# A change to a kernel

A Trainium2 kernel in Tile for eight cores. Each change is traced through the code before it is run; then its result is given, and at the end why.

## The inputs

From the reference program:

~~~python
kernel_name = 'mk_adj_resnorm_d4_adj_512_b93380'
~~~

The reference program's inputs, by name, type and shape, before any split over the cores:

~~~text
x: bfloat16 [2708, 512]
adj: bfloat16 [2708, 2708]
L0_gnn_W: bfloat16 [512, 512]
L0_gnn_b: bfloat16 [512]
L1_gnn_W_Q: bfloat16 [512, 512]
L1_gnn_W_K: bfloat16 [512, 512]
L1_gnn_W_V: bfloat16 [512, 512]
L2_gnn_Wq: bfloat16 [512, 512]
L2_gnn_bq: bfloat16 [512]
L2_gnn_Wk: bfloat16 [512, 512]
L2_gnn_bk: bfloat16 [512]
L2_gnn_Wv: bfloat16 [512, 512]
L2_gnn_bv: bfloat16 [512]
L3_gnn_W: bfloat16 [512, 512]
L3_gnn_b: bfloat16 [512]
~~~

## The kernel

This version passes the check below.

~~~python
import math
from concourse import mybir
import concourse.bass as bass
from concourse.libnrt import PhysicalAddress
from concourse.masks import make_identity
from concourse.replica_groups import get_dma_mask_from_physical, logical_to_physical_core_id
F32 = mybir.dt.float32
BF = mybir.dt.bfloat16
HF = mybir.dt.float16
ALU = mybir.AluOpType
ACTF = mybir.ActivationFunctionType
AX = mybir.AxisListType
N = 2708
D = 512
R = 8
L = 339
W = (128, 128, 83)
O = (0, 128, 256)
T = 3
W2 = W[2]
W2L = N - (R - 1) * L - O[2]
REM = N - 2 * R * 128
KU = (R, R, -(-REM // 128))
KT = sum(KU)
KBASE = (0, R, 2 * R)
KL = REM - (KU[2] - 1) * 128
PAD = KT * 128 - N
CB = (0, R * 128, 2 * R * 128)
CW = (R * 128, R * 128, REM)
SL = D // R
ISQ = 1.0 / math.sqrt(D)
GROUPS = [list(range(8))]
MESH = ("core_a", "core_b", "hbm")
def input_shard_spec():
    return {
        "L0_gnn_W": (MESH, None),
        "L1_gnn_W_K": (MESH, None),
        "L2_gnn_Wk": (None, MESH),
        "L2_gnn_Wv": (MESH, None),
    }
def kernel(tc, ins, outs):
    nc = tc.nc
    adj, x, out = ins["adj"], ins["x"], outs[0]
    pid = nc.sync.partition_id()
    with (
        tc.sbuf_pool(name="cst", bufs=1) as cst,
        tc.sbuf_pool(name="big", bufs=1) as big,
        tc.sbuf_pool(name="wk", bufs=3) as wk,
        tc.tile_pool(name="dram", bufs=1, space=bass.MemoryType.DRAM) as dram,
        tc.psum_pool(name="tp", bufs=2) as tpp,
        tc.psum_pool(name="acc", bufs=2) as accp,
        tc.psum_pool(name="sps", bufs=4) as sp,
        tc.manual_schedule(),
    ):
        nc.scalar.preload_act_table_set("natural_log_exp_and_others")
        def load_w(key, name, tag, eng=nc.sync):
            pool, bufs = (big, 3) if tag == "PT" else (cst, 1)
            w = pool.tile([128, 4, D], BF, name=name, tag=tag, bufs=bufs)
            eng.dma_start(out=w[:], in_=ins[key].rearrange("(c p) d -> p c d", p=128))
            return w
        def load_s(eng, key, name):
            w = cst.tile([SL, D], BF, name=name)
            eng.dma_start(out=w[:], in_=ins[key][:, :])
            return w
        X = [big.tile([128, KU[u], D], BF, name=f"X{u}", tag=f"V{u}") for u in range(T)]
        xr = x[0:R * L - L, :].rearrange("(r l) d -> l r d", l=L)
        wks = load_s(nc.scalar, "L1_gnn_W_K", "wks")
        wq = cst.tile([128, 4, D], BF, name="wq", tag="r0")
        def load_wq(h, eng):
            d = slice(h * 256, h * 256 + 256)
            eng.dma_start(out=wq[:, :, d], in_=ins["L1_gnn_W_Q"].rearrange("(c p) d -> p c d", p=128)[:, :, d])
        load_wq(0, nc.scalar)
        A = big.tile([128, T, N], BF, name="A")
        row0 = pid * L
        HALF = 4 * L
        for n0, n1 in ((0, HALF), (HALF, N)):
            nc.sync.dma_start(out=A[:, 0, n0:n1], in_=adj[bass.ds(row0, 128), n0:n1])
        nc.sync.dma_start(out=A[:, 1, :], in_=adj[bass.ds(row0 + O[1], 128), :])
        row4 = nc.s_assert_within(row0 + (O[2] + W2L) - 4 * (pid // 7), 0, N - (W2 - W2L),
                                  skip_runtime_bounds_check_because="core 7 is moved back by 4 rows")
        def load_a2():
            nc.sync.dma_start(out=A[0:W2L, 2, :], in_=adj[bass.ds(row0 + O[2], W2L), :])
            nc.sync.dma_start(out=A[W2L:W2, 2, :], in_=adj[bass.ds(row4, W2 - W2L), :])
        def load_x(u, r0, r1, eng=nc.sync):
            n = min(r1, 7)
            eng.dma_start(out=X[u][:, r0:n, :], in_=xr[O[u]:O[u] + 128, r0:n, :])
            if r1 == R:
                b = 7 * L + O[u]
                eng.dma_start(out=X[u][:, 7, :], in_=x[b:b + 128, :])
        load_x(0, 0, 2)
        nc.vector.memset(X[2][:, KU[2] - 1, :], 0.0)
        xl = big.tile([128, T, D], BF, name="xl")
        bb = cst.tile([128, 3, D], BF, name="bb")
        def behind(ap):
            gate = dram.tile([1, 1], F32, name="gate")
            nc.sync.dma_start(out=gate[:], in_=ap)
        def load_x2():
            for r in range(R):
                src, n, dst = r * L + O[2], (W2L if r == R - 1 else W2), r * W2
                while n:
                    k, p = divmod(dst, 128)
                    m = min(n, 128 - p)
                    nc.sync.dma_start(out=X[2][p:p + m, k, :], in_=x[src:src + m, :])
                    src, dst, n = src + m, dst + m, n - m
        def load_rest():
            nc.sync.dma_start(out=xl[:, 0:2, :], in_=x[bass.ds(row0, 256), :].rearrange("(t p) d -> p t d", p=128))
            nc.sync.dma_start(out=xl[0:W2L, 2, :], in_=x[bass.ds(row0 + O[2], W2L), :])
            nc.sync.dma_start(out=xl[W2L:W2, 2, :], in_=x[bass.ds(row4, W2 - W2L), :])
            for i, key in enumerate(("L0_gnn_b", "L2_gnn_bv", "L3_gnn_b")):
                nc.sync.dma_start(out=bb[:, i, :], in_=ins[key].rearrange("(o d) -> o d", o=1).to_broadcast([128, D]))
        idb = cst.tile([128, 128], BF, name="idb")
        make_identity(nc, idb[:])
        idh = cst.tile([128, 128], HF, name="idh")
        nc.gpsimd.tensor_copy(idh[:], idb[:])
        idf = cst.tile([128, 128], F32, name="idf")
        nc.gpsimd.tensor_copy(idf[:], idb[:])
        ones = cst.tile([1, 128], BF, name="ones")
        nc.vector.memset(ones[:], 1.0)
        onesf = cst.tile([128, 1], F32, name="onesf")
        nc.vector.memset(onesf[:], 1.0)
        onesg = cst.tile([1, 128], F32, name="onesg")
        nc.vector.memset(onesg[:], 1.0)
        eps = cst.tile([128, 2], F32, name="eps")
        nc.vector.memset(eps[:, 0:1], 1e-5)
        nc.vector.memset(eps[:, 1:2], 1e-8)
        w0t = cst.tile([128, 4, SL], BF, name="w0t")
        pack1 = cst.tile([128, 2 * SL + 1], F32, name="pack1")
        pack = cst.tile([128, 8, SL], BF, name="pack")
        dg = cst.tile([128, T, 3], F32, name="dg")
        dgs = cst.tile([128, 1], F32, name="dgs")
        nc.vector.memset(dg[:], 1.0)
        def spread(dst, src, pattern):
            with tc.collective(replica_groups=GROUPS, shared_outs=[dst], sems=1) as cc:
                inc = cc.remote_dma_broadcast_einops(dst, src, remote_sem=cc.sems[0], repeat=pattern)
                cc.wait_inc(cc.sems[0], inc, acquire=[dst])
        dve, act = nc.vector.tensor_copy, nc.scalar.copy
        Ar = big.tile([128, T, REM + PAD], BF, name="Ar")
        nc.vector.memset(Ar[:, :, REM:REM + PAD], 0.0)
        AT = big.tile([128, KT, L], BF, name="AT")
        SPLIT = (2108, N, 1000)
        def degree(t):
            w = W[t]
            junk = wk.tile([128, N + PAD], BF, name="junk", tag="Pt", bufs=2)
            n, n0 = SPLIT[t], HALF if t == 0 else 0
            for i, (a, b) in enumerate(((n0, n), (0, n0))[::-1] if n0 else ((0, n),)):
                nc.vector.tensor_scalar(out=junk[0:w, a:b], in0=A[0:w, t, a:b], scalar1=1.0, scalar2=0.0, op0=ALU.mult,
                                        op1=ALU.add, accum_out=dg[0:w, t, 2 * i:2 * i + 1])
            if n < N:
                nc.scalar.activation(junk[0:w, n:N], A[0:w, t, n:N], ACTF.Copy, accum_out=dg[0:w, t, 1:2])
        def inv_sqrt_degree(t):
            if t == 0:
                nc.vector.tensor_reduce(out=dgs[:], in_=dg[:, 0, :], op=ALU.add, axis=AX.X)
            elif SPLIT[t] < N:
                nc.vector.tensor_tensor(out=dg[:, t, 0:1], in0=dg[:, t, 0:1], in1=dg[:, t, 1:2], op=ALU.add)
            nc.scalar.activation(lnd[:, t:t + 1], dg[:, t, 0:1] if t else dgs[:], ACTF.Ln, bias=eps[:, 1:2])
            nc.scalar.activation(dis[:, t:t + 1], lnd[:, t:t + 1], ACTF.Exp, scale=-0.5)
        def pack_rest(t):
            w = W[t]
            nc.gpsimd.tensor_copy(Ar[0:w, t, 0:7 * W2].rearrange("p (r f) -> p r f", r=7),
                                  A[0:w, t, 0:7 * L].rearrange("p (r l) -> p r l", r=7)[:, :, O[2]:L])
            nc.gpsimd.tensor_copy(Ar[0:w, t, 7 * W2:REM], A[0:w, t, 7 * L + O[2]:N])
        def transpose_a(t, u, cp, pool=tpp):
            w = W[t]
            ps = pool.tile([128, R, 128], BF, name="tpA", tag={tpp: "tp", sp: "s", accp: "acc"}[pool])
            for j in range(KU[u]):
                src = A[0:w, t, j * L + O[u]:j * L + O[u] + 128] if u < 2 else Ar[0:w, t, j * 128:j * 128 + 128]
                nc.tensor.transpose(ps[:, j, 0:w], src, idb[0:w, 0:w])
            cp(AT[:, KBASE[u]:KBASE[u] + KU[u], O[t]:O[t] + w], ps[:, 0:KU[u], 0:w])
        def transpose_s(src, dst):
            ps = accp.tile([128, 4, SL], BF, name="tpS", tag="acc")
            for c in range(4):
                nc.tensor.transpose(ps[:, c, :], src[:, c * 128:(c + 1) * 128], idb[0:SL, 0:SL])
            nc.scalar.copy(dst, ps[:])
        wqt = big.tile([128, 4, D], BF, name="wqt", tag="PT", bufs=3)
        qs = cst.tile([128, 4], F32, name="qs")
        def transpose_q(c):
            ps = accp.tile([128, D], BF, name="tpW", tag="acc")
            for r in range(4):
                nc.tensor.transpose(ps[:, r * 128:(r + 1) * 128], wq[:, r, c * 128:(c + 1) * 128], idb[:])
            nc.scalar.activation(wqt[:, c, :], ps[:], ACTF.Copy, accum_out=qs[:, c:c + 1])
        dis = cst.tile([128, T], F32, name="dis")
        lnd = cst.tile([128, T], F32, name="lnd")
        disg = [cst.tile([128, R, 1], F32, name=f"disg{u}") for u in range(2)]
        disd = dram.tile([R, W2], F32, name="disd")
        disr = cst.tile([128, KU[2]], F32, name="disr")
        w0g = cst.tile([128, R, 4, SL], BF, name="w0g", tag="G2")
        wkt = cst.tile([128, 4, SL], BF, name="wkt")
        qb = wk.tile([128, 4, 128], BF, name="qb", tag="vl")
        g = {}
        def g1_mean():
            nc.gpsimd.tensor_scalar(out=qs[:], in0=qs[:], scalar1=-1.0 / D, scalar2=None, op0=ALU.mult)
            for c in range(4):
                nc.gpsimd.tensor_scalar(out=qb[:, c, :], in0=idb[:], scalar1=0.0, scalar2=qs[:, c:c + 1],
                                        op0=ALU.mult, op1=ALU.add)
        def g1_product():
            g["p"] = accp.tile([128, 4, SL], F32, name="gps", tag="acc")
            for m in range(4):
                for c in range(4):
                    nc.tensor.matmul(g["p"][:, m, :], lhsT=wqt[:, c, m * 128:(m + 1) * 128], rhs=wkt[:, c, :],
                                     start=(c == 0), stop=False)
                for c in range(4):
                    nc.tensor.matmul(g["p"][:, m, :], lhsT=qb[:, c, :], rhs=wkt[:, c, :], start=False, stop=(c == 3))
        def scale_x(k0, k1):
            for k in range(k0, k1):
                u = 0 if k < R else 1 if k < 2 * R else 2
                j, m = k - KBASE[u], KL if k == KT - 1 else 128
                s = disg[u][0:m, j, :] if u < 2 else disr[0:m, j:j + 1]
                nc.vector.tensor_scalar(out=X[u][0:m, j, :], in0=X[u][0:m, j, :], scalar1=s, scalar2=None,
                                        op0=ALU.mult)
        def xk(k, c):
            u = 0 if k < R else 1 if k < 2 * R else 2
            return X[u][:, k - KBASE[u], c * 128:(c + 1) * 128]
        with tc.collective(replica_groups=GROUPS, shared_outs=[disg[0][:], disg[1][:], disd[:]], sems=3) as cc:
            def send_dis(t):
                if t < 2:
                    return cc.remote_dma_broadcast_einops(disg[t][:], dis[:, t:t + 1], remote_sem=cc.sems[t],
                                                          repeat="R p f -> S p R f")
                return cc.remote_dma_broadcast_einops(disd[:], dis[0:W2, 2:3], remote_sem=cc.sems[2],
                                                      repeat="R p f -> S R (p f)")
            transpose_s(wks, wkt[:])
            transpose_q(0)
            transpose_q(1)
            degree(0)
            inv_sqrt_degree(0)
            pack_rest(0)
            inc0 = send_dis(0)
            cc.wait_inc(cc.sems[0], inc0, acquire=[disg[0][:]])
            behind(dis[0:1, 0:1])
            load_x(0, 2, 4)
            load_x(0, 4, 8)
            load_a2()
            w0s = load_s(nc.sync, "L0_gnn_W", "w0s")
            load_wq(1, nc.sync)
            transpose_a(0, 0, dve)
            transpose_a(0, 1, act)
            transpose_a(0, 2, act, sp)
            degree(1)
            inv_sqrt_degree(1)
            pack_rest(1)
            inc1 = send_dis(1)
            cc.wait_inc(cc.sems[1], inc1, acquire=[disg[1][:]])
            behind(dis[0:1, 1:2])
            load_x(1, 0, 4)
            load_x(1, 4, 8)
            load_x2()
            transpose_a(1, 0, dve, sp)
            transpose_a(1, 1, act)
            transpose_a(1, 2, act)
            scale_x(0, 8)
            degree(2)
            inv_sqrt_degree(2)
            pack_rest(2)
            inc2 = send_dis(2)
            cc.wait_inc(cc.sems[2], inc2, acquire=[disd[:]])
        dflat = disd[:, :].rearrange("r p -> (r p)")
        def load_dis():
            nc.sync.dma_start(out=disr[:, 0:KU[2] - 1],
                                in_=dflat[0:(KU[2] - 1) * 128].rearrange("(k p) -> p k", p=128))
            nc.sync.dma_start(out=disr[0:KL, KU[2] - 1:KU[2]],
                                in_=dflat[(KU[2] - 1) * 128:REM].rearrange("(p k) -> p k", k=1))
        gm = cst.tile([128, 2], F32, name="gm")
        gx = cst.tile([1, 1], F32, name="gx")
        pack1g = cst.tile([128, R, 2 * SL + 1], F32, name="pack1g")
        def g1_absmax():
            nc.vector.tensor_reduce(out=gm[:, 0:1], in_=g["p"][:], op=ALU.max, axis=AX.XY, apply_absolute_value=True)
        def g1_max():
            g["m"] = accp.tile([128, 128], F32, name="mps", tag="acc")
            nc.tensor.matmul(g["m"][0:1, :], lhsT=gm[:, 0:1], rhs=idf[:], start=True, stop=True)
            nc.vector.tensor_reduce(out=gx[:], in_=g["m"][0:1, :], op=ALU.max, axis=AX.X)
            nc.vector.tensor_scalar(out=gx[:], in0=gx[:], scalar1=1e-30, scalar2=None, op0=ALU.max)
        def g1_scale():
            mps = g["m"]
            nc.tensor.matmul(mps[:, 0:1], lhsT=onesg[:], rhs=gx[:], start=True, stop=True)
            nc.vector.reciprocal(gm[:, 1:2], mps[:, 0:1])
            nc.vector.tensor_copy(pack1[:, 2 * SL:2 * SL + 1], mps[:, 0:1])
            nc.vector.tensor_scalar(out=pack1[:, 0:2 * SL].bitcast(HF),
                                    in0=g["p"][:].rearrange("p c f -> p (c f)"),
                                    scalar1=gm[:, 1:2], scalar2=None, op0=ALU.mult)
            with tc.collective(replica_groups=GROUPS, shared_outs=[w0g[:], pack1g[:]], sems=2) as cc:
                inc = cc.remote_dma_broadcast_einops(w0g[:], w0t[:], remote_sem=cc.sems[0],
                                                     repeat="R p c f -> S p R c f")
                inc2 = cc.remote_dma_broadcast_einops(pack1g[:], pack1[:], remote_sem=cc.sems[1],
                                                      repeat="R p f -> S p R f")
                cc.wait_inc(cc.sems[0], inc, acquire=[w0g[:]])
                cc.wait_inc(cc.sems[1], inc2, acquire=[pack1g[:]])
        hps = [sp.tile([128, 256], F32, name="hps", tag="s") for c in range(4)]
        def hidden(k0, k1):
            for k in range(k0, k1):
                for c in range(4):
                    nc.tensor.matmul(hps[c][:], lhsT=xk(k, c), rhs=AT[:, k, 0:256],
                                     start=(k == 0), stop=(k == KT - 1))
        load_dis()
        load_rest()
        def load_rest2():
            behind(pack1[0:1, 0:1])
            for name, load in (("wv", lambda: load_w("L1_gnn_W_V", "wv", "r2")),
                               ("wvs", lambda: load_s(nc.sync, "L2_gnn_Wv", "wvs")),
                               ("w2q", lambda: load_w("L2_gnn_Wq", "w2q", "PT"))):
                late[name] = load()
            nc.sync.dma_start(out=wk2s[:], in_=ins["L2_gnn_Wk"].rearrange("(c p) s -> p c s", p=128))
            nc.sync.dma_start(out=bq4[:], in_=ins["L2_gnn_bq"].rearrange("(c p) -> c p", p=128))
        late = {}
        wk2s = cst.tile([128, 4, SL], BF, name="wk2s")
        bq4 = cst.tile([4, 128], BF, name="bq4")
        hidden(0, 6)
        transpose_a(2, 0, dve, accp)
        transpose_a(2, 1, act)
        hidden(6, 7)
        transpose_s(w0s, w0t[:])
        transpose_a(2, 2, dve)
        hidden(7, 8)
        transpose_q(2)
        transpose_q(3)
        g1_mean()
        scale_x(8, 12)
        hidden(8, 11)
        scale_x(12, 16)
        g1_product()
        g1_absmax()
        hidden(11, 13)
        g1_max()
        scale_x(16, 18)
        hidden(13, 15)
        g1_scale()
        load_rest2()
        scale_x(18, KT)
        hidden(15, KT)
        res = {}
        for t in range(T):
            r = wk.tile([128, D], F32, name="res")
            nc.gpsimd.tensor_tensor(out=r[0:W[t], :], in0=xl[0:W[t], t, :], in1=bb[0:W[t], 0, :], op=ALU.add)
            res[0, t] = r
        h0 = big.tile([128, 4, L], BF, name="h0")
        for c in range(4):
            (dve, act)[c % 2](h0[:, c, 0:256], hps[c][:])
        G1 = cst.tile([128, 4, R, SL], HF, name="G1")
        smax = cst.tile([128, 2], F32, name="smax")
        ratio = cst.tile([128, R], F32, name="ratio")
        srs = pack1g[:, :, 2 * SL:2 * SL + 1]
        sc1 = cst.tile([128, 1], F32, name="sc1")
        nsc1 = cst.tile([128, 1], F32, name="nsc1")
        def g1_unpack():
            nc.vector.tensor_reduce(out=smax[:, 0:1], in_=srs, op=ALU.max, axis=AX.XY)
            nc.vector.tensor_scalar(out=sc1[:], in0=smax[:, 0:1], scalar1=ISQ, scalar2=None, op0=ALU.mult)
            nc.vector.tensor_scalar(out=nsc1[:], in0=smax[:, 0:1], scalar1=-ISQ, scalar2=None, op0=ALU.mult)
            nc.vector.reciprocal(smax[:, 1:2], smax[:, 0:1])
            nc.vector.tensor_scalar(out=ratio[:].unsqueeze(2), in0=srs, scalar1=smax[:, 1:2], scalar2=None, op0=ALU.mult)
            for r in range(R):
                part = pack1g[:, r, 0:2 * SL].bitcast(HF).rearrange("p (c f) -> p c f", c=4)
                if r % 2:
                    nc.scalar.activation(G1[:, :, r, :], part, ACTF.Copy, scale=ratio[:, r:r + 1])
                else:
                    nc.vector.tensor_scalar(out=G1[:, :, r, :], in0=part, scalar1=ratio[:, r:r + 1], scalar2=None,
                                            op0=ALU.mult)
        def layernorm(xp, t, odt, name, ebias=None, st=None):
            w = W[t]
            mv = wk.tile([128, 2], F32, name="mv")
            rs = wk.tile([128, 2], F32, name="rs")
            if st is None:
                st = wk.tile([128, 1, 6], F32, name="st")
                nc.vector.bn_stats(out=st[0:w, 0, :], in_=xp[0:w, :])
            nc.vector.bn_aggr(out=mv[0:w, :], in_=st[0:w, :, :].rearrange("p a b -> p (a b)"))
            nc.scalar.activation(rs[0:w, 0:1], mv[0:w, 1:2], ACTF.Ln,
                                 bias=eps[0:w, 0:1] if ebias is None else ebias)
            nc.scalar.activation(rs[0:w, 1:2], rs[0:w, 0:1], ACTF.Exp, scale=-0.5)
            def end():
                xn = wk.tile([128, D], odt, name=name, tag="x", bufs=6)
                nc.vector.tensor_scalar(out=xn[0:w, :], in0=xp[0:w, :], scalar1=mv[0:w, 0:1], scalar2=rs[0:w, 1:2],
                                        op0=ALU.subtract, op1=ALU.mult)
                return xn
            return end
        xs = {1: {}, 2: {}, 3: {}}
        hts = {1: {}, 2: {}, 3: {}}
        def transpose_x(layer, t):
            w = W[t]
            wp = w + w % 2
            ps = tpp.tile([128, 4, wp], HF, name="tpX", tag="tp")
            for c in range(4):
                nc.tensor.transpose(ps[:, c, 0:w], xs[layer][t][0:w, c * 128:(c + 1) * 128], idh[0:w, 0:w])
            ht = wk.tile([128, 4, w], HF, name="ht", tag=f"ht{t}", bufs=2)
            nc.scalar.copy(ht[:], ps[:, :, 0:w])
            hts[layer][t] = ht
        def project(ht, t, w):
            ps = sp.tile([128, D], F32, name="pj", tag="s")
            for c in range(4):
                nc.tensor.matmul(ps[0:W[t], :], lhsT=ht[:, c, :], rhs=w(c), start=(c == 0), stop=(c == 3))
            return ps
        Hs, Vs, tts, vls = {}, {}, {}, {}
        def send_h(layer, u):
            if u < 2:
                H = big.tile([128, R, 4, W[u]], HF, name=f"H{layer}{u}", tag=f"H{u}")
                spread(H[:], hts[layer][u][:], "R p c f -> S p R c f")
                Hs[layer, u] = H[:].rearrange("p r c f -> p c r f")
            else:
                H = big.tile([128, 4, R, W2], HF, name=f"H{layer}{u}", tag=f"H{u}")
                spread(H[:], hts[layer][u][:], "R p c f -> S p c R f")
                Hs[layer, u] = H[:]
        def send_v(layer, u):
            if layer not in Vs:
                Vs[layer] = [big.tile([128, KU[i], D], BF, name=f"V{layer}{i}", tag=f"{'H' if layer == 3 else 'V'}{i}")
                             for i in range(T)]
            V, vl = Vs[layer], vls[layer, u]
            if u < 2:
                spread(V[u][:], vl[:], "R p f -> S p R f")
                return
            nc.vector.memset(V[2][:, KU[2] - 1, :], 0.0)
            vd = dram.tile([R * W2, D], BF, name="vd")
            spread(vd[:], vl[0:W2, :], "R p f -> S (R p) f")
            n = (KU[2] - 1) * 128
            nc.sync.dma_start(out=V[2][:, 0:KU[2] - 1, :], in_=vd[0:n, :].rearrange("(k p) d -> p k d", p=128))
            nc.sync.dma_start(out=V[2][0:KL, KU[2] - 1, :], in_=vd[n:REM, :])
        G2 = cst.tile([128, 4, R, SL], BF, name="G2")
        crl = cst.tile([1, SL], F32, name="crl")
        crow = cst.tile([128, 4], F32, name="crow")
        crd = dram.tile([R, SL], F32, name="crd")
        packg = cst.tile([128, R, 8, SL], BF, name="packg")
        def left(layer, t):
            w, ht = W[t], hts[layer][t]
            ps = accp.tile([128, 4, w], F32, name="tt", tag="acc")
            for c in range(4):
                for k in range(4):
                    gk = (G1 if layer == 1 else G2)[:, k, 2 * c:2 * c + 2, :]
                    nc.tensor.matmul(ps[:, c, :], lhsT=gk, rhs=ht[:, k, :], start=(k == 0), stop=(k == 3))
            tt = wk.tile([128, 4, w], HF if layer == 1 else BF, name="tt", tag=f"tt{t}", bufs=1)
            if layer == 1:
                act(tt[:], ps[:])
            else:
                for c in range(4):
                    nc.scalar.activation(tt[:, c, :], ps[:, c, :], ACTF.Identity, bias=crow[:, c:c + 1], scale=ISQ / 2)
            tts[layer, t] = tt
        def values(layer, t):
            w = W[t]
            ps = project(hts[layer][t], t, (lambda c: late["wv"][:, c, :]) if layer == 1 else (lambda c: packg[:, :, c, :]))
            vl = wk.tile([128, D], BF, name="vl")
            nc.scalar.copy(vl[0:w, :], ps[0:w, :])
            vls[layer, t] = vl
        def end0(t):
            w = W[t]
            ps = sp.tile([128, D], F32, name="y0", tag="s")
            for c in range(4):
                nc.tensor.matmul(ps[0:w, :], lhsT=h0[:, c, O[t]:O[t] + w], rhs=w0g[:, :, c, :],
                                 start=(c == 0), stop=(c == 3))
            xp = wk.tile([128, D], F32, name="xp", bufs=2)
            nc.vector.scalar_tensor_tensor(out=xp[0:w, :], in0=ps[0:w, :], scalar=dis[0:w, t:t + 1],
                                           in1=res[0, t][0:w, :], op0=ALU.mult, op1=ALU.add)
            return xp
        hp2 = accp.tile([128, 4, W2], F32, name="hp2", tag="acc")
        def hidden2(c):
            for k in range(KT):
                nc.tensor.matmul(hp2[:, c, :], lhsT=xk(k, c), rhs=AT[:, k, O[2]:L],
                                 start=(k == 0), stop=(k == KT - 1))
        hidden2(0)
        g1_unpack()
        xp0 = end0(0)
        norm0 = layernorm(xp0, 0, HF, "x1")
        xp1 = end0(1)
        xs[1][0] = norm0()
        hidden2(1)
        hidden2(2)
        transpose_x(1, 0)
        send_h(1, 0)
        norm1 = layernorm(xp1, 1, HF, "x1")
        xs[1][1] = norm1()
        hidden2(3)
        act(h0[:, :, O[2]:L], hp2[:])
        left(1, 0)
        transpose_x(1, 1)
        send_h(1, 1)
        xp2 = end0(2)
        cnt = cst.tile([128, T], F32, name="cnt")
        deg1 = cst.tile([128, T], F32, name="deg1")
        dege = cst.tile([128, T], F32, name="dege")
        cnt2 = cst.tile([128, T, 2], F32, name="cnt2")
        nc.vector.memset(cnt2[:], 1.0)
        db = big.tile([128, T, D], BF, name="db", tag="xl")
        crs = {}
        def count(t):
            w = W[t]
            for h in range(2):
                junk = big.tile([128, N // 2], BF, name="S", bufs=3)
                nc.vector.tensor_scalar(out=junk[0:w, :], in0=A[0:w, t, h * N // 2:(h + 1) * N // 2], scalar1=0.0,
                                        scalar2=0.0, op0=ALU.not_equal, op1=ALU.add, accum_out=cnt2[0:w, t, h:h + 1])
        def count_end():
            nc.vector.tensor_tensor(out=cnt[:], in0=cnt2[:, :, 0], in1=cnt2[:, :, 1], op=ALU.add)
            nc.vector.tensor_scalar(out=cnt[:], in0=cnt[:], scalar1=1.0, scalar2=None, op0=ALU.max)
            nc.vector.tensor_scalar(out=deg1[:], in0=cnt[:], scalar1=1.0, scalar2=None, op0=ALU.add)
            nc.vector.tensor_tensor(out=dege[:], in0=cnt[:], in1=cnt[:], op=ALU.mult)
            nc.vector.tensor_scalar(out=dege[:], in0=dege[:], scalar1=1e-5, scalar2=None, op0=ALU.mult)
            for t in range(T):
                nc.vector.tensor_scalar(out=db[:, t, :], in0=bb[:, 2, :], scalar1=cnt[:, t:t + 1], scalar2=None,
                                        op0=ALU.mult)
        peak = cst.tile([128, T, W2], F32, name="peak")
        peakb = cst.tile([128, 128], BF, name="peakb")
        nc.vector.memset(peakb[:], 0.0)
        peakf = cst.tile([128, W2], F32, name="peakf")
        peakr = cst.tile([128, 1], F32, name="peakr")
        peakd = cst.tile([128, W2], BF, name="peakd")
        onesb = cst.tile([128, 128], BF, name="onesb")
        nc.vector.memset(onesb[:], 1.0)
        onesl = cst.tile([128, 1], BF, name="onesl")
        nc.vector.memset(onesl[:], 0.0)
        nc.vector.memset(onesl[0:KL, :], 1.0)
        def residual(layer, t):
            if layer == 2:
                r = wk.tile([128, D], F32, name="res")
                nc.gpsimd.tensor_tensor(out=r[0:W[t], :], in0=xs[2][t][0:W[t], :], in1=bb[0:W[t], 1, :], op=ALU.add)
                res[2, t] = r
            else:
                res[layer, t] = xs[layer][t]
        class Attention:
            def __init__(self, layer, groups):
                self.layer, self.groups = layer, groups
                self.Pt = [wk.tile([128, N + PAD], BF, name="Pt", bufs=2) for t in range(2)]
                for p in self.Pt:
                    nc.vector.memset(p[:, N:N + PAD], 0.0)
                self.mx = [wk.tile([128, 6], F32, name="mx") for t in range(2)]
                self.nm = [wk.tile([128, T], F32, name="nm") for t in range(2)]
                self.sm = [wk.tile([128, T], F32, name="sm") for t in range(2)]
                self.fs = [wk.tile([128, T], F32, name="f") for t in range(2)]
                self.rss = [wk.tile([128, 5], F32, name="ss") for t in range(T)]
                self.PT = {2: big.tile([128, KT, W2], BF, name="PT", bufs=3)}
                self.ST = big.tile([128, KT, W2], F32, name="ST")
                nc.vector.memset(self.ST[:, KT - 1, :], -1.0e30)
            def scores_short(self, i):
                layer, u, tt, ST = self.layer, self.groups[i], tts[self.layer, 2], self.ST
                H = Hs[layer, u].rearrange("p c r f -> p c (r f)") if u == 2 else Hs[layer, u]
                op = ALU.mult if layer == 1 else ALU.add
                for k0, k1 in ((0, 4), (4, KU[u])):
                    ps = sp.tile([128, 4, W2], F32, name="spt", tag="s")
                    for k in range(k0, k1):
                        m = KL if KBASE[u] + k == KT - 1 else 128
                        for c in range(4):
                            nodes = H[:, c, k, :] if u < 2 else H[:, c, k * 128:k * 128 + m]
                            nc.tensor.matmul(ps[0:m, k - k0, :], lhsT=nodes, rhs=tt[:, c, :], start=(c == 0),
                                             stop=(c == 3))
                    a, b = KBASE[u] + k0, KBASE[u] + k1
                    if b == KT:
                        b -= 1
                        nc.vector.tensor_tensor(out=ST[0:KL, b, :], in0=ps[0:KL, k1 - 1 - k0, :],
                                                in1=AT[0:KL, b, O[2]:L], op=op)
                    nc.vector.tensor_tensor(out=ST[:, a:b, :], in0=ps[:, 0:b - a, :], in1=AT[:, a:b, O[2]:L], op=op)
                nc.vector.tensor_reduce(out=peak[:, i, :], in_=ST[:, KBASE[u]:KBASE[u] + KU[u], :].rearrange("p k f -> p f k"),
                                        op=ALU.max, axis=AX.X)
                if i:
                    nc.vector.tensor_tensor(out=peakb[:, 0:W2] if i == T - 1 else peak[:, i, :], in0=peak[:, i, :],
                                            in1=peak[:, i - 1, :], op=ALU.max)
            def peak_rows(self):
                ps = accp.tile([128, 128], BF, name="pkt", tag="acc")
                nc.tensor.transpose(ps[:], peakb[:], idb[:])
                nc.vector.tensor_reduce(out=peakr[:], in_=ps[:], op=ALU.max, axis=AX.X)
                nc.vector.tensor_scalar(out=peakd[:], in0=idb[:, 0:W2], scalar1=peakr[:], scalar2=None, op0=ALU.mult)
            def shift_short(self):
                ps = accp.tile([128, W2], F32, name="pkb", tag="acc")
                nc.tensor.matmul(ps[:], lhsT=onesb[:], rhs=peakd[:], start=True, stop=True)
                dve(peakf[:], ps[:])
                for i, u in enumerate(self.groups):
                    part = self.ST[:, KBASE[u]:KBASE[u] + KU[u], :]
                    (nc.vector if i == 0 and self.layer == 2 else nc.gpsimd).tensor_tensor(out=part, in0=part,
                                            in1=peakf[:].unsqueeze(1).to_broadcast([128, KU[u], W2]), op=ALU.subtract)
            def exps_short(self, groups):
                for u in groups:
                    part = self.ST[:, KBASE[u]:KBASE[u] + KU[u], :]
                    nc.scalar.activation(self.PT[2][:, KBASE[u]:KBASE[u] + KU[u], :], part, ACTF.Exp,
                                         scale=sc1[:] if self.layer == 1 else 2.0)
            def scores(self, i, t, between=None):
                layer, w, u = self.layer, W[t], self.groups[i]
                H, Pt, mx, nm, sm, fs = Hs[layer, u], self.Pt[t], self.mx[t], self.nm[t], self.sm[t], self.fs[t]
                S = big.tile([128, R * 128], F32, name="S", bufs=3)
                pss = {}
                def products(g):
                    ps = pss[g] = sp.tile([128, 4, W[u]], F32, name="sps", tag="s")
                    for c in range(4):
                        nc.tensor.matmul(ps[0:w, :, :], lhsT=tts[layer, t][:, c, :], rhs=H[:, c, 4 * g:4 * g + 4, :],
                                         start=(c == 0), stop=(c == 3))
                if between:
                    products(0)
                    products(1)
                    between()
                for g in range(2):
                    if not between:
                        products(g)
                    ps = pss[g]
                    if u < 2:
                        src = ps[0:w, :, :]
                        if g == 0:
                            av = A[0:w, t, 0:4 * L].rearrange("p (r l) -> p r l", r=4)[:, :, O[u]:O[u] + 128]
                        else:
                            av = A[0:w, t, O[u] + 4 * L - 211:O[u] + 4 * L - 211 + 4 * L].rearrange(
                                "p (r l) -> p r l", r=4)[:, :, 211:L]
                        sv = S[0:w, g * 512:g * 512 + 512].rearrange("p (r f) -> p r f", r=4)
                    else:
                        c0 = g * 4 * W2
                        c1 = min(c0 + 4 * W2, REM)
                        src = ps[0:w, :, :].rearrange("p r f -> p (r f)")[:, 0:c1 - c0]
                        av = Ar[0:w, t, c0:c1]
                        sv = S[0:w, c0:c1]
                    nc.vector.tensor_tensor_reduce(
                        out=sv, in0=src, in1=av, scale=1.0 if layer == 1 else 2.0, scalar=-3.0e38,
                        op0=ALU.mult if layer == 1 else ALU.add, op1=ALU.max,
                        accum_out=mx[0:w, 2 * i + g:2 * i + g + 1])
                nu = nm[0:w, i:i + 1]
                neg = wk.tile([128, 6], F32, name="neg")
                nc.vector.tensor_scalar(out=neg[0:w, 0:2 * i + 2], in0=mx[0:w, 0:2 * i + 2],
                                        scalar1=nsc1[0:w, :] if layer == 1 else -1.0, scalar2=3.0e38, op0=ALU.mult,
                                        op1=ALU.min, accum_out=nu)
                if i == T - 1:
                    nc.scalar.activation(fs[0:w, :], nm[0:w, :], ACTF.Exp, bias=nu, scale=-1.0)
                nc.scalar.activation(Pt[0:w, CB[u]:CB[u] + CW[u]], S[0:w, 0:CW[u]], ACTF.Exp, bias=nu,
                                     scale=sc1[0:w, :] if layer == 1 else 1.0, accum_out=sm[0:w, i:i + 1])
            def total(self, t):
                w, ss = W[t], self.rss[t]
                nc.vector.tensor_tensor_reduce(out=ss[0:w, 0:T], in0=self.sm[t][0:w, :], in1=self.fs[t][0:w, :],
                                               scale=1.0, scalar=0.0, op0=ALU.mult, op1=ALU.add,
                                               accum_out=ss[0:w, 3:4])
                nc.vector.reciprocal(ss[0:w, 4:5], ss[0:w, 3:4])
                nc.vector.tensor_scalar(out=ss[0:w, 0:T], in0=self.fs[t][0:w, :], scalar1=ss[0:w, 4:5], scalar2=None,
                                        op0=ALU.mult)
            def transpose_p(self, t, i, cp, pool=(tpp, "tp")):
                w, u = W[t], self.groups[i]
                if i == 0:
                    self.PT[t] = big.tile([128, KT, w], BF, name="PT", bufs=3)
                PT = self.PT[t]
                ps = pool[0].tile([128, R, w + w % 2], BF, name="tpP", tag=pool[1])
                for j in range(KU[u]):
                    k = KBASE[u] + j
                    nc.tensor.transpose(ps[:, j, 0:w], self.Pt[t][0:w, k * 128:k * 128 + 128], idb[0:w, 0:w])
                cp(PT[:, KBASE[u]:KBASE[u] + KU[u], :], ps[:, 0:KU[u], 0:w])
            def add(self, xp, ps, t, i):
                w = W[t]
                nc.vector.scalar_tensor_tensor(out=xp[0:w, :], in0=ps, scalar=self.rss[t][0:w, i:i + 1],
                                               in1=(res[self.layer, t] if i == 0 else xp)[0:w, :], op0=ALU.mult,
                                               op1=ALU.add)
            def begin(self):
                for t in range(T):
                    residual(self.layer, t)
            def apply(self, t, hooks, pool=(accp, "acc")):
                w, V = W[t], Vs[self.layer]
                xp = wk.tile([128, D], F32, name="xp", bufs=2)
                k = 0
                for i, u in enumerate(self.groups):
                    pv = pool[0].tile([128, D], F32, name="pv", tag=pool[1])
                    for j in range(KU[u]):
                        nc.tensor.matmul(pv[0:w, :], lhsT=self.PT[t][:, KBASE[u] + j, :], rhs=V[u][:, j, :],
                                         start=(j == 0), stop=(j == KU[u] - 1))
                        for hook in hooks.get(k, ()):
                            hook()
                        k += 1
                    self.add(xp, pv[0:w, :], t, i)
                return xp
            def apply_short(self, t, hooks, pool=(accp, "acc")):
                w, V, PT = W[t], Vs[self.layer], self.PT[t]
                ks = [(u, j) for u in self.groups for j in range(KU[u])]
                done = 0
                pv = pool[0].tile([128, 4, w], F32, name="pvt", tag=pool[1])
                part = peak[:, 0, :]
                for c in range(4):
                    if c == 1:
                        nc.vector.tensor_reduce(out=part, in_=PT[:, 0:KT - 1, :].rearrange("p k f -> p f k"), op=ALU.add,
                                                axis=AX.X)
                    for n, (u, j) in enumerate(ks):
                        nc.tensor.matmul(pv[:, c, :], lhsT=V[u][:, j, c * 128:(c + 1) * 128], rhs=PT[:, KBASE[u] + j, :],
                                         start=(n == 0), stop=(n == KT - 1))
                    while done < KT * (c + 1) // 4:
                        for hook in hooks.get(done, ()):
                            hook()
                        done += 1
                ob = wk.tile([128, 4, w], BF, name="ob", tag="ob", bufs=2)
                act(ob[:], pv[:])
                def end():
                    sums = tpp.tile([128, 1], F32, name="sums", tag="tp")
                    nc.tensor.matmul(sums[0:w, :], lhsT=part, rhs=onesf[:], start=True, stop=False)
                    nc.tensor.matmul(sums[0:w, :], lhsT=PT[:, KT - 1, :], rhs=onesl[:], start=False, stop=True)
                    nc.vector.reciprocal(self.rss[t][0:w, 0:1], sums[0:w, :])
                    xp = wk.tile([128, D], F32, name="xp", bufs=2)
                    ps = tpp.tile([128, 4, 128], BF, name="tpO", tag="tp")
                    for c in range(4):
                        nc.tensor.transpose(ps[0:w, c, :], ob[:, c, :], idb[:])
                    self.add(xp, ps[0:w, :, :].rearrange("p c f -> p (c f)"), t, 0)
                    return xp
                return end
            def norm(self, xp, t):
                xs[self.layer + 1][t] = layernorm(xp, t, HF, f"x{self.layer + 1}")()
            def finish(self, tiles, after, extra=lambda: None):
                tp, nl = self.transpose_p, self.layer + 1
                self.scores_short(1)
                self.scores_short(2)
                if self.layer == 1:
                    self.begin()
                free = (sp, "s")
                self.scores(1, 0)
                if self.layer == 1:
                    self.scores(2, 0)
                    self.peak_rows()
                    tp(0, 0, act)
                    self.scores(1, 1)
                    tp(0, 1, dve)
                    self.shift_short()
                    self.scores(2, 1)
                    tp(0, 2, act)
                else:
                    self.scores(2, 0, self.peak_rows)
                    tp(0, 0, dve)
                    self.shift_short()
                    self.exps_short(self.groups[0:2])
                    self.scores(1, 1)
                    self.exps_short(self.groups[2:3])
                    tp(0, 1, act)
                    self.begin()
                    self.scores(2, 1)
                    tp(0, 2, dve)
                tp(1, 0, dve, free)
                tp(1, 1, act, free)
                self.total(0)
                a, b, c = tiles
                late = {}
                def run(t, hooks, *pool):
                    if t == 2:
                        end = self.apply_short(t, hooks, *pool)
                        late[0] = lambda: layernorm(end(), t, HF, f"x{nl}")
                    else:
                        xp = self.apply(t, hooks, *pool)
                        xs[nl][t] = layernorm(xp, t, HF, f"x{nl}")()
                def next_rows(t):
                    first, last = (14, 17) if t != 2 else (15, 18)
                    hooks = {first: [lambda: transpose_x(nl, t)], last: [lambda: after(t)]}
                    if t == 2:
                        def begin():
                            late[1] = late[0]()
                        def end():
                            xs[nl][t] = late[1]()
                        hooks[2], hooks[6] = [begin], [end]
                    return hooks
                run(a, {6: [extra], 12: [lambda: tp(1, 2, act), lambda: self.total(1)]})
                run(b, next_rows(a), free)
                return self.apply(c, next_rows(b), free)
        values(1, 0)
        norm2 = layernorm(xp2, 2, HF, "x1")
        left(1, 1)
        xs[1][2] = norm2()
        count(0)
        count(1)
        values(1, 1)
        transpose_x(1, 2)
        send_h(1, 2)
        bqp = tpp.tile([128, 4], BF, name="bqp", tag="tp")
        nc.tensor.transpose(bqp[:], bq4[:], idb[0:4, 0:4])
        bqt = cst.tile([128, 4], BF, name="bqt")
        act(bqt[:], bqp[:])
        transpose_s(late["wvs"], pack[:, 0:4, :])
        g2 = sp.tile([128, 4, SL], F32, name="g2", tag="s")
        for m in range(4):
            for c in range(4):
                nc.tensor.matmul(g2[:, m, :], lhsT=late["w2q"][:, c, m * 128:(m + 1) * 128], rhs=wk2s[:, c, :],
                                 start=(c == 0), stop=(c == 3))
        act(pack[:, 4:8, :], g2[:])
        crp = accp.tile([128, SL], F32, name="crp", tag="acc")
        for c in range(4):
            nc.tensor.matmul(crp[0:1, :], lhsT=bqt[:, c:c + 1], rhs=wk2s[:, c, :], start=(c == 0), stop=(c == 3))
        nc.scalar.mul(crl[:], crp[0:1, :], ISQ / 2)
        at = Attention(1, (0, 1, 2))
        at.scores(0, 0)
        count(2)
        left(1, 2)
        values(1, 2)
        for u in range(T):
            send_v(1, u)
        at.scores(0, 1)
        at.scores_short(0)
        w3 = load_w("L3_gnn_W", "w3", "r0")
        def extra():
            at.exps_short(at.groups)
            count_end()
            spread(packg[:], pack[:], "R p c f -> S p R c f")
            nc.gpsimd.tensor_copy(G2[:], packg[:, :, 4:8, :].rearrange("p r c f -> p c r f"))
            spread(crd[:], crl[:], "R p f -> S R (p f)")
            nc.sync.dma_start(out=crow[:], in_=crd[:, :].rearrange("r f -> (r f)").rearrange("(c p) -> p c", p=128))
        xp1 = at.finish((0, 2, 1), lambda t: send_h(2, t), extra)
        norm1 = layernorm(xp1, 1, HF, "x2")
        left(2, 0)
        xs[2][1] = norm1()
        values(2, 0)
        left(2, 2)
        transpose_x(2, 1)
        send_h(2, 1)
        values(2, 2)
        at = Attention(2, (0, 2, 1))
        at.scores(0, 0)
        at.scores_short(0)
        left(2, 1)
        values(2, 1)
        for u in (0, 2, 1):
            send_v(2, u)
        at.scores(0, 1)
        dxs = {}
        def begin3(t):
            w = W[t]
            ps = project(hts[3][t], t, lambda c: w3[:, c, :])
            vl = wk.tile([128, D], BF, name="vl")
            act(vl[0:w, :], ps[0:w, :])
            vls[3, t] = vl
            cr = wk.tile([128, D], BF, name="cr")
            if w < 128:
                nc.vector.memset(cr[:], 0.0)
            nc.vector.scalar_tensor_tensor(out=cr[0:w, :], in0=ps[0:w, :], scalar=deg1[0:w, t:t + 1],
                                           in1=db[0:w, t, :], op0=ALU.mult, op1=ALU.add)
            crs[t] = cr
            dx = wk.tile([128, D], F32, name="dx", tag="res")
            nc.scalar.activation(dx[0:w, :], xs[3][t][0:w, :], ACTF.Copy, scale=cnt[0:w, t:t + 1])
            dxs[t] = dx
            send_v(3, t)
        def begin3_last(t):
            cr = wk.tile([128, D], BF, name="cr")
            vl = wk.tile([128, D], BF, name="vl")
            dx = wk.tile([128, D], F32, name="dx", tag="res")
            V, d = Vs[3][t], [slice(0, 256), slice(256, 512)]
            ps = [accp.tile([128, 256], F32, name="pj", tag="acc") for h in range(2)]
            for h in range(2):
                for c in range(4):
                    nc.tensor.matmul(ps[h][:], lhsT=hts[3][t][:, c, :], rhs=w3[:, c, d[h]], start=(c == 0), stop=(c == 3))
                act(vl[:, d[h]], ps[h][:])
            with tc.collective(replica_groups=GROUPS, shared_outs=[V[:]], sems=2) as cc:
                for h in range(2):
                    inc = cc.remote_dma_broadcast_einops(V[:, :, d[h]], vl[:, d[h]], remote_sem=cc.sems[h],
                                                         repeat="R p f -> S p R f")
                    cc.wait_inc(cc.sems[h], inc, acquire=[V[:, :, d[h]]])
            for h in range(2):
                nc.vector.scalar_tensor_tensor(out=cr[:, d[h]], in0=ps[h][:], scalar=deg1[:, t:t + 1],
                                               in1=db[:, t, d[h]], op0=ALU.mult, op1=ALU.add)
            nc.scalar.activation(dx[:], xs[3][t][:], ACTF.Copy, scale=cnt[:, t:t + 1])
            crs[t], dxs[t], vls[3, t] = cr, dx, vl
        at.norm(at.finish((2, 0, 1), begin3), 1)
        avs = [[sp.tile([128, 256], F32, name="av", tag="s") for h in range(2)] for t in range(2)]
        order = (2, 0, 1)
        def pool3(u, t, hooks={}):
            for j in range(KU[u]):
                for h in range(2):
                    nc.tensor.matmul(avs[t][h][:], lhsT=AT[:, KBASE[u] + j, O[t]:O[t] + 128],
                                     rhs=Vs[3][u][:, j, h * 256:h * 256 + 256],
                                     start=(u == order[0] and j == 0), stop=False)
                if j in hooks:
                    hooks[j]()
        def pool3_last(u, t, h):
            d = slice(h * 256, h * 256 + 256)
            nc.tensor.matmul(avs[t][h][:], lhsT=idb[:], rhs=crs[t][:, d], start=False, stop=False)
            for j in range(KU[u]):
                nc.tensor.matmul(avs[t][h][:], lhsT=AT[:, KBASE[u] + j, O[t]:O[t] + 128], rhs=Vs[3][u][:, j, d],
                                 start=False, stop=(j == KU[u] - 1))
        Og = [big.tile([W[u], R, D], BF, name=f"O{u}", tag=f"V{u}") for u in range(T)]
        pool3(2, 0)
        pool3(2, 1)
        transpose_x(3, 1)
        pool3(0, 0, {2: lambda: begin3_last(1)})
        pool3(0, 1)
        pts = {}
        def short3(us, c):
            d = slice(c * 128, c * 128 + 128)
            if us[0] == order[0]:
                pts[c] = accp.tile([128, W2], F32, name="avt", tag="acc")
                nc.tensor.matmul(pts[c][:], lhsT=crs[2][:, d], rhs=idb[:, 0:W2], start=True, stop=False)
            for u in us:
                for j in range(KU[u]):
                    nc.tensor.matmul(pts[c][:], lhsT=Vs[3][u][:, j, d], rhs=AT[:, KBASE[u] + j, O[2]:L],
                                     start=False, stop=(u == order[-1] and j == KU[u] - 1))
        orr = out[0:(R - 1) * L, :].rearrange("(r l) d -> l r d", l=L)
        os = {}
        with tc.collective(replica_groups=GROUPS, shared_outs=[o[:] for o in Og], sems=T) as cc:
            cuts = (0, 3, 4)
            back = [tpp.tile([128, cuts[h + 1] - cuts[h], 128], BF, name="tpO", tag="tp") for h in range(2)]
            ob = wk.tile([128, 4, W2], BF, name="ob", tag="ob", bufs=2)
            sth = [wk.tile([128, 2, 6], F32, name="sth") for t in range(T)]
            xps = {}
            def last3(c, us=order):
                short3(us, c)
                nc.scalar.activation(ob[:, c, :], pts[c][:], ACTF.Relu)
            def turn(c):
                nc.tensor.transpose(back[c // 3][0:W2, c % 3, :], ob[:, c, :], idb[:])
            def half(t, h):
                w = W[t]
                d = slice(h * 256, h * 256 + 256) if t < 2 else slice(cuts[h] * 128, cuts[h + 1] * 128)
                if not h:
                    xps[t] = wk.tile([128, D], F32, name="xp", bufs=2)
                if t < 2:
                    nc.vector.scalar_tensor_tensor(out=xps[t][:, d], in0=avs[t][h][:], scalar=0.0, in1=dxs[t][:, d],
                                                   op0=ALU.max, op1=ALU.add)
                else:
                    nc.vector.tensor_tensor(out=xps[t][0:w, d], in0=back[h][0:w, :, :].rearrange("p c f -> p (c f)"),
                                            in1=dxs[t][0:w, d], op=ALU.add)
                nc.vector.bn_stats(out=sth[t][0:w, h, :], in_=xps[t][0:w, d])
            def norm3(t):
                return layernorm(xps[t], t, BF, "xo", dege[0:W[t], t:t + 1], sth[t])
            pool3_last(1, 0, 0)
            half(0, 0)
            pool3_last(1, 0, 1)
            half(0, 1)
            norm = norm3(0)
            pool3_last(1, 1, 0)
            os[0] = norm()
            half(1, 0)
            pool3_last(1, 1, 1)
            half(1, 1)
            last3(0)
            norm = norm3(1)
            os[1] = norm()
            last3(1)
            turn(0)
            last3(2)
            turn(1)
            short3(order[0:2], 3)
            turn(2)
            half(2, 0)
            last3(3, order[2:3])
            turn(3)
            half(2, 1)
            os[2] = norm3(2)()
            for arm in tc.SwitchCoreId([mybir.EngineType.Pool]):
                rank = arm.logical % R
                def core(r):
                    return logical_to_physical_core_id(arm.logical - rank + r, arm.node_id_4)
                to = PhysicalAddress.from_phys(core(0), node_id=arm.node_id_4)
                if not rank:
                    cc.wait_entry_barrier(synchronizes=[o[:] for o in Og])
                for t in range(T):
                    if rank:
                        cc.remote_dma(Og[t][:, rank, :], os[t][0:W[t], :], remote_sem=cc.sems[t], pid=to.pnc,
                                      routing_id=to.rid, dma_engine_mask=get_dma_mask_from_physical(arm.pa.phys, to.phys))
                    else:
                        total = sum(get_dma_mask_from_physical(core(r), to.phys).bit_count() for r in range(1, R))
                        cc.wait_inc(cc.sems[t], total, acquire=[Og[t][:]])
        with tc.If(pid == 0):
            def store_own(t):
                nc.sync.dma_start(out=out[O[t]:O[t] + W[t], :], in_=os[t][0:W[t], :])
            def store_others(t):
                if t < 2:
                    b = O[t] + 128
                    rows = out[b:b + (R - 1) * L, :].rearrange("(r l) d -> l r d", l=L)[L - 128:L, :, :]
                    nc.sync.dma_start(out=rows, in_=Og[t][:, 1:R, :])
                    return
                nc.sync.dma_start(out=orr[O[t]:O[t] + W[t], 1:R - 1, :], in_=Og[t][:, 1:R - 1, :])
                base = (R - 1) * L + O[t]
                nc.sync.dma_start(out=out[base:base + W2L, :], in_=Og[t][0:W2L, R - 1, :])
            store_own(0)
            store_others(0)
            store_own(1)
            store_others(1)
            store_own(2)
            store_others(2)
~~~

## The check

Each version is built for the chip and then run in the instruction-level simulator with its race detector on. The run must end, and the outputs must be finite and agree with the reference within bounds. A version can fail by a data race, a semaphore race, a deadlock, NaN or inf, wrong values, a read of memory that it has not written, or a refusal by the build. The simulator fills memory that was never written with NaN and refuses most reads of bytes that still belong to an earlier tile. Tile gives a tile its slot at its first write; tiles of one tag take their slots in the order in which the code first writes them, while other ready work may be reordered; a deadlock over slots is found when the kernel is built.

## Change 1, to the kernel above

~~~diff
--- before.py
+++ after.py
@@ -137,7 +137,7 @@
         Ar = big.tile([128, T, REM + PAD], BF, name="Ar")
         nc.vector.memset(Ar[:, :, REM:REM + PAD], 0.0)
         AT = big.tile([128, KT, L], BF, name="AT")
-        SPLIT = (2108, N, 1000)
+        SPLIT = (2108, 1450, 1850)
         def degree(t):
             w = W[t]
             junk = wk.tile([128, N + PAD], BF, name="junk", tag="Pt", bufs=2)
@@ -232,21 +232,23 @@
             w0s = load_s(nc.sync, "L0_gnn_W", "w0s")
             load_wq(1, nc.sync)
             transpose_a(0, 0, dve)
-            transpose_a(0, 1, act)
+            transpose_a(0, 1, dve)
             transpose_a(0, 2, act, sp)
+            pack_rest(1)
+            transpose_a(1, 0, dve, sp)
+            scale_x(0, 2)
+            transpose_a(1, 1, act)
+            transpose_a(1, 2, act)
+            scale_x(2, 4)
             degree(1)
             inv_sqrt_degree(1)
-            pack_rest(1)
             inc1 = send_dis(1)
             cc.wait_inc(cc.sems[1], inc1, acquire=[disg[1][:]])
             behind(dis[0:1, 1:2])
             load_x(1, 0, 4)
             load_x(1, 4, 8)
             load_x2()
-            transpose_a(1, 0, dve, sp)
-            transpose_a(1, 1, act)
-            transpose_a(1, 2, act)
-            scale_x(0, 8)
+            scale_x(4, 8)
             degree(2)
             inv_sqrt_degree(2)
             pack_rest(2)
~~~

### Trace

1. The diff, in order.
 - `SPLIT` becomes `(2108, 1450, 1850)`: the DVE/ACT column ranges in `degree(1)` and `degree(2)`, with `junk` (tag "Pt") and `dg`.
 - `transpose_a(0, 1, ...)` drains through `dve`: one "tp" bank into `AT[:, 8:16, 0:128]`.
 - `pack_rest(1)` and the three `transpose_a(1, ·)` move above `degree(1)`: `Ar`, `AT`, tags "s" and "tp".
 - `scale_x(0, 8)` splits into (0,2), (2,4) and (4,8), the first two ahead of `degree(1)`: `X[0]`, `disg[0]`.

2. Degree sums. For t=1, `n, n0 = SPLIT[t], HALF if t == 0 else 0` gives 1450 and 0. The loop is `((0, n),)`, so DVE accumulates columns 0..1449 into `dg[0:128, 1, 0:1]`. `if n < N` now holds, so ACT accumulates 1450..2707 into `dg[0:128, 1, 1:2]`. Does anything add that second part? `elif SPLIT[t] < N` is now true for t=1, and column 1 is added to column 0. The ranges cover 1450 + 1258 = 2708 columns once. For t=2 they are 1850 + 858 = 2708. For t=0 nothing alters. The 1.0 from the memset is overwritten in both summed columns on rows in use; rows 83..127 at t=2 become 2, which is finite.

3. `junk`. Can the two engines collide on it? DVE writes 0:1450 and ACT writes 1450:2708, disjoint bytes. With bufs=2 the three tiles take slots 0, 1, 0; the third waits for t=0's DVE and ACT writers, both far earlier on their queues. The bf16 start at byte 2900 is element-aligned. SBUF use does not grow.

4. Transpose (0,1) through DVE. The PSUM tile is 8·128·2 = 2048 bytes, one bank. DVE may read PSUM at bf16, and the Trainium skill's PSUM page allows any dtype for reads. The output is bf16 in SBUF. "tp" goes (0,0) slot 0, (0,1) slot 1, (1,1) slot 0, (1,2) slot 1. Now (1,1) waits for a DVE copy issued before it, as does (1,2); neither earlier copy stands behind the later transpose.

5. Slots of "s". `transpose_a(0, 2, act, sp)` and then `transpose_a(1, 0, dve, sp)` keep their relative order, and the four `hps` tiles are first written later, in `hidden(0, 6)`. Two earlier tiles and four banks give no circular wait: their copies sit before `hidden`.

6. Do the moved transposes read ready bytes? `A[:, 1, :]` is loaded by a sync DMA issued before either `behind`. `transpose_a(1, 2)` reads `Ar[0:128, 1, j*128 ...]` for j=0..5, up to column 768. `pack_rest(1)`, now before it, writes 0:588 and 588:660, and the early memset covers 660:768. The outputs are `AT[:, ..., 128:256]`, disjoint from t=0's columns. `pack_rest(1)` stays after `send_dis(0)`, so it does not hold back that send.

7. Early scaling. `scale_x(0, 2)` multiplies `X[0][:, 0:2]` by `disg[0][:, j, :]`. Is the exchange finished? `cc.wait_inc(cc.sems[0], inc0, acquire=[disg[0][:]])` is written earlier and names exactly that buffer; sems[1] and sems[2] guard other buffers. The rows come from `load_x(0, 0, 2)`; k=2,3 come from `load_x(0, 2, 4)`, also earlier. The final `scale_x(4, 8)` reads rows loaded by `load_x(0, 4, 8)`. Each k in 0..7 is scaled once, before `hidden` reads it.

8. Could DVE now wait for ever? `degree(1)` on DVE stands behind `scale_x(2, 4)`, which needs remote `disg[0]` and the load behind `behind(dis[0:1, 0:1])`. That gate needs only this core's `dis` column 0, from `degree(0)`. Each core's `send_dis(0)` also needs `degree(0)`, ahead of all new DVE work, and nothing of that new work. The second gate needs `dis` column 1, but the loads that `scale_x(2, 4)` needs are ahead of it on sync. So a slow core delays its peers without a cycle, and `send_dis(1)` follows on every core.

9. ACT order. Copies for (0,2), (1,1) and (1,2) now precede the ACT part of `degree(1)`. (1,1) needs PE, which needs the DVE copy of (0,0); DVE has that before `scale_x(0, 2)`. (1,2) needs the DVE copy of (0,1), likewise earlier. The DVE add in `inv_sqrt_degree(1)` waits for ACT, and ACT awaits nothing later on DVE. No loop closes.

10. Weighing. The riskiest new access is the early read of `disg[0]` on DVE; the `wait_inc` with `acquire=[disg[0][:]]` above it closes it. The new second partial sum is closed by the `elif`. Numerics change only in fp32 summation order. No fault is found, so the forecast is a pass.

Verdict before the run: it passes the check (chance of passing: 93 in 100).

### Result

The version passed the check.

## Why change 1 passed

A near version produced NaN or inf:

~~~text
concourse.bass_interp.WorkerFailure: Worker process crashed during simulation: 1 (exit code 1), 2 (exit code 1), 3 (exit code 1), 4 (exit code 1), 5 (exit code 1), 6 (exit code 1), 7 (exit code 1), 8 (exit code 1)
Worker 1 raised bass_rust.NonfiniteError: tpA_264 has 84480 nan elements, 85.9375%
(The other workers' errors are in this exception's `raised`, and on stderr.)
~~~

From that version to this one:

~~~diff
--- before.py
+++ after.py
@@ -235,4 +235,5 @@
             transpose_a(0, 1, dve)
             transpose_a(0, 2, act, sp)
+            pack_rest(1)
             transpose_a(1, 0, dve, sp)
             scale_x(0, 2)
@@ -242,5 +243,4 @@
             degree(1)
             inv_sqrt_degree(1)
-            pack_rest(1)
             inc1 = send_dis(1)
             cc.wait_inc(cc.sems[1], inc1, acquire=[disg[1][:]])
~~~

The place where the near version breaks is `transpose_a(1, 2, act)`, now ahead of `degree(1)`. For u=2 its source is not `A` but `Ar[0:w, t, j * 128:j * 128 + 128]`, and columns 0:660 of `Ar` are filled for that row tile only by `pack_rest`. This version writes `pack_rest(1)` first: its two Pool copies cover columns 0:581 and 581:660, and the early memset covers 660:768. Tile then orders the transposes after those writes.

The near version leaves `pack_rest(1)` after `inv_sqrt_degree(1)`, so no earlier write covers columns 0:660 of `Ar[:, 1, :]`. The message fits exactly: 128 · 660 = 84480 NaN elements, and 84480 / 0.859375 = 98304 = 128 · 6 · 128, the operand `ps[:, 0:KU[u], 0:w]` with `KU[2]` = 6. The finite remainder, 128 · 108, is the memset padding. The message names no instruction; the ACT copy reading `ps` is likely where it was raised.

The deciding rule comes from the code and the check: dependencies follow written order, so a read needs its writer above it, and unwritten memory is NaN. Before the change, `pack_rest(1)` already stood above all three transposes. The early `scale_x` reads wait for `disg[0]` through `acquire=[disg[0][:]]`. No run on a chip is shown.

The trace in hindsight. The forecast was right. Step 6 decided it: it asked who writes `Ar` and found that `pack_rest(1)`, "now before it", covers the columns up to 660. The near version's NaN count confirms that boundary.

Step 6 has one false number: "writes 0:588 and 588:660". `7 * W2` is 7 · 83 = 581, so the ranges are 0:581 and 581:660; the coverage to 660 stands.

Step 10 ranked the `disg[0]` read as riskiest, while the near run broke at the `Ar` read that step 6 had closed. The pass settles, for the simulator, the doubts over slots in steps 4 and 5, the early scaling in step 7 and the waits in steps 8 and 9.

To carry over. When a reader is moved earlier, check for each of its sources, including a repacked copy used only on one branch, that the writer is still above it for that same tile index.
